# A change to a kernel

A Trainium2 kernel in raw Bass. Each change is traced through the code before it is run; then its result is given, and at the end why.

## The inputs

The reference program's inputs, by name, type and shape:

~~~text
L0_attn_hidden_states: float32 [4, 512, 256]
L0_attn_norm1_w: float32 [256]
L0_attn_in_proj_w: float32 [256, 1288]
L0_attn_conv_w: float32 [768, 4]
L0_attn_conv_b: float32 [768]
L0_attn_dt_bias: float32 [8]
L0_attn_A_log: float32 [8]
L0_attn_D_param: float32 [8]
L0_attn_mixer_norm_w: float32 [512]
L0_attn_out_proj_w: float32 [512, 256]
L0_attn_norm2_w: float32 [256]
L0_attn_gate_w: float32 [256, 704]
L0_attn_up_w: float32 [256, 704]
L0_attn_down_w: float32 [704, 256]
L0_ffn_gate_w: float32 [256, 8]
L0_ffn_w1: float32 [8, 256, 896]
L0_ffn_w2: float32 [8, 896, 256]
L0_ffn_w3: float32 [8, 256, 896]
~~~

## The kernel

This version passes the check below. Parts that the changes do not touch are left out, as marked.

~~~python
from contextlib import ExitStack
import numpy as np
import concourse.bass as bass
from concourse import mybir
P = 128
SEQS, SEQ = 4, 512
TOKENS = SEQS * SEQ
CH = SEQ // P
D = 256
KD = D // P
INNER = 512
HEADS, HD = 8, 64
STATE = 128
CONV = INNER + 2 * STATE
CB = CONV // P
TAPS = 4
PROJ = 2 * INNER + 2 * STATE + HEADS
INTER = 704
JB = -(-INTER // P)
REST = INTER - (JB - 1) * P
assert 2 * REST == P
E, TOP = 8, 2
M = 896
MB = M // P
SQ = 32
HALF = M // 2
TILES = TOKENS * TOP // P + E - 1
LIST = TOKENS // P
SLOT_TILES = E * LIST + TILES - E - LIST + 1
EXPERT = 2 * KD * M + MB * D
EARLY = 2
assert EARLY % 2 == 0 and E % 2 == 0 and TILES % 2 == 1
LN_EPS, RMS_EPS = 1e-5, 1e-6
SERIES = 8
F32 = mybir.dt.float32
I32 = mybir.dt.int32
ALU = mybir.AluOpType
ACT = mybir.ActivationFunctionType
AX = mybir.AxisListType.X
C_ID, C_UPTO, C_AFTER, C_BEFORE, C_ONES = 0, P, 2 * P, 3 * P, 4 * P
C_RANK = 5 * P
C_LISTS = C_RANK + E
C_FULL = C_LISTS + E
C_TILE = C_FULL + LIST
C_ROW = C_TILE + TILES
C_TOKEN = C_ROW + 1
C_POW = C_TOKEN + SEQS * CH
N_CONST = C_POW + 4
V_N1, V_MN, V_N2 = 0, KD, KD + 4
V_CW = V_N2 + KD
V_CB = V_CW + CB * TAPS
V_DTB = V_CB + CB
V_ALOG = V_DTB + HEADS
V_D = V_ALOG + HEADS
N_VEC = V_D + HEADS
# ... lines 56 to 74 left out
    def __init__(self, eng, sem, length):
        self.eng, self.sem, self.length = eng, sem, length
    def start(self, n):
        self.n, self.k = n, 0
    def then(self, ins):
        self.k += 1
        assert self.k <= self.length
        ins.then_inc(self.sem, 1)
        self.eng.wait_ge(self.sem, self.n * self.length + self.k)
    def end(self):
        assert self.k == self.length, (self.k, self.length)
def nth(n, per, k):
    return n * per + (k + 1)
def build(nc, hidden, vecs, consts, empty, in_proj, out_proj, gate_w, up_w, down_w,
          router_w, w1, w2, w3, out):
    xn_rows = nc.dram_tensor("xn_rows", [TOKENS + P, D], F32).ap()
    lists = nc.dram_tensor("lists", [SLOT_TILES * P, 2], F32).ap()
    ctx = ExitStack()
    with ctx:
        def sem(name):
            return ctx.enter_context(nc.semaphore(name))
        COLS = 53200
        big = ctx.enter_context(nc.sbuf_tensor("big", [P, COLS], F32))
        at = [EARLY * EXPERT]
        def cols(*shape):
            n = int(np.prod(shape))
            a = at[0]
            at[0] += n
            assert at[0] <= COLS, at[0]
            v = big[:, a:a + n]
            if len(shape) == 2:
                v = v.rearrange("p (a b) -> p a b", b=shape[1])
            if len(shape) == 3:
                v = v.rearrange("p (a b c) -> p a b c", b=shape[1], c=shape[2])
            return v
# ... lines 110 to 116 left out
        xdt = cols(2, INNER)
        xdtd = cols(2, INNER)
        xsd = cols(2, INNER)
        bg = cols(2, 2 * P)
        gm = cols(2, P)
        mda = cols(2, HEADS * P)
        em = cols(2, HEADS * P)
        yb = cols(2, INNER)
        yTs = cols(4, P)
        st = cols(INNER)
        ab = cols(D)
        junk_y = cols(INNER)
        SOON = at[0] // EXPERT
# ... lines 130 to 141 left out
        dec = cols(3, CH, HEADS)
        dtx, dta, dtu, dtd, dtr, dts, dts2, dtq, dtp, dtl, dtv, dA = (cols(CH, HEADS) for _ in range(12))
# ... lines 144 to 146 left out
        cur_mv = cols(CH, 2)
        st6b = cols(CH, 6)
        mv2 = cols(CH, 2)
        late_end = at[0]
        at[0] = E * EXPERT
        moe_small = at[0]
        xg = cols(2, KD * P)
# ... lines 154 to 191 left out
        tri_upto = cst[:, C_UPTO:C_UPTO + P]
        tri_after = cst[:, C_AFTER:C_AFTER + P]
# ... lines 194 to 197 left out
        ps = ctx.enter_context(nc.psum_tensor("ps", [P, 8 * 512], F32))
        def bank(k, n=1):
            return ps[:, k * 512:(k + n) * 512]
# ... lines 201 to 205 left out
        dt_ps, dt_taken, dt_abs, dt_exp, dA_ready, dec_ps, dec_taken = map(sem, ("dt_ps", "dt_taken", "dt_abs", "dt_exp", "dA_ready", "dec_ps", "dec_taken"))
        xbc_ps, tap_done, conv_taken, xc_ready = map(sem, ("xbc_ps", "tap_done", "conv_taken", "xc_ready"))
        z_ps, z_taken = map(sem, ("z_ps", "z_taken"))
        xs_ps, xs_taken, bg_ps, bg_taken, seg_ps, seg_taken = map(sem, ("xs_ps", "xs_taken", "bg_ps", "bg_taken", "seg_ps", "seg_taken"))
        mda_ready, xdt_ready, xdtd_ready, xsd_ready, em_ready = map(sem, ("mda_ready", "xdt_ready", "xdtd_ready", "xsd_ready", "em_ready"))
        off_ps, off_scaled, y_ps, y_taken, s_ps, s_taken, y3_ready, y4_ready, ssy_ready, ry_ready = map(sem, ("off_ps", "off_scaled", "y_ps", "y_taken", "s_ps", "s_taken", "y3_ready", "y4_ready", "ssy_ready", "ry_ready"))
        yT_ps, yT_taken, o_ps, o_taken, xh_ready, ssh_ready, rh_ready = map(sem, ("yT_ps", "yT_taken", "o_ps", "o_taken", "xh_ready", "ssh_ready", "rh_ready"))
        h2_ready, h2T_ps, h2T0_taken, h2T1_taken = map(sem, ("h2_ready", "h2T_ps", "h2T0_taken", "h2T1_taken"))
# ... lines 214 to 223 left out
        ALL = slice(0, CH)
        HALVES = ((SEQS - 1, slice(0, CH // 2)), (SEQS, slice(CH // 2, CH)))
        def over_seqs(eng, body):
            body(0, False, True)
            with eng.Fori(1, SEQS - 1) as b:
                body(b, True, True)
            body(SEQS - 1, True, False)
        block = ctx.enter_context(nc.Block())
        @block.sync
        def _(sp):
            xv = hidden.rearrange("(t p) d -> p t d", p=P)
            sp.dma_start(x[:, 0:CH, :], xv[:, 0:CH, :]).then_inc(x_first, 16)
            sp.dma_start(cst, consts).then_inc(small_in, 16)
            sp.dma_start(vec, vecs).then_inc(small_in, 16)
            sp.dma_start(win, in_proj.rearrange("(k p) n -> p k n", p=P)).then_inc(win_in, 16)
            sp.dma_start(wout, out_proj.rearrange("(k p) n -> p k n", p=P)).then_inc(wout_in, 16)
            sp.dma_start(x[:, CH:, :], xv[:, CH:, :]).then_inc(x_rest, 16)
            for w, full_part, half_part in ((gate_w, wgate, 0), (up_w, wup, REST)):
                w = w.rearrange("(k p) n -> p k n", p=P)
                sp.dma_start(full_part, w[:, :, 0:INTER - REST]).then_inc(rest_in, 16)
                sp.dma_start(wlast[:, :, half_part:half_part + REST], w[:, :, INTER - REST:INTER]).then_inc(rest_in, 16)
            sp.dma_start(wdown[:, 0:JB - 1, :], down_w[0:(JB - 1) * P, :].rearrange("(k p) n -> p k n", p=P)).then_inc(rest_in, 16)
            sp.dma_start(wdown[P - REST:P, JB - 1, :], down_w[(JB - 1) * P:INTER, :]).then_inc(rest_in, 16)
            sp.dma_start(wr, router_w.rearrange("(k p) n -> p k n", p=P)).then_inc(rest_in, 16)
            sp.dma_start(lists, empty).then_inc(lists_in, 16)
            sp.wait_ge(zeroed, 1)
            sp.dma_start(xn_rows[TOKENS:, :], zero).then_inc(pads_out, 16)
            sp.dma_start(out[TOKENS:, :], zero).then_inc(pads_out, 16)
            def load_expert(e, done):
                a = e * EXPERT
                for w, off in ((w1, 0), (w3, KD * M)):
                    sp.dma_start(big[:, a + off:a + off + KD * M].rearrange("p (k n) -> p k n", k=KD),
                                 w[e].rearrange("(k p) n -> p k n", p=P)).then_inc(done, 16)
                sp.dma_start(big[:, a + 2 * KD * M:a + EXPERT].rearrange("p (k n) -> p k n", k=MB),
                             w2[e].rearrange("(k p) n -> p k n", p=P)).then_inc(done, 16)
            def load_next(e):
                if e > EARLY:
                    sp.wait_ge(expert_in, 48 * (e - EARLY))
                load_expert(e, expert_in)
            for e in range(EARLY):
                load_expert(e, early_in)
            x1_rows = out[0:TOKENS, :].rearrange("(t p) d -> p t d", p=P)
            xn_tiles = xn_rows[0:TOKENS, :].rearrange("(t p) d -> p t d", p=P)
            def body(b, prev, nxt):
                sp.wait_ge(down_taken, nth(b, CH, CH - 1))
                sp.dma_start(x1_rows[:, bass.ds(b * CH, CH), :], x[:, bass.ds(b * CH, CH), :]).then_inc(x1_out, 16)
                sp.wait_ge(xn_ready, nth(b, 1, 0) if nxt else SEQS + 1)
                sp.dma_start(xn_tiles[:, bass.ds(b * CH, CH), :], xn).then_inc(xn_out, 16)
            body(0, False, True)
            with sp.Fori(1, SEQS - 1) as b:
                body(b, True, True)
            sp.wait_ge(o_taken, SEQS * CH)
            sp.wait_ge(ssy_ready, SEQS * CH)
            for e in range(EARLY, SOON):
                load_next(e)
            body(SEQS - 1, True, False)
            sp.wait_ge(x1_out, 16 * SEQS)
            sp.wait_ge(xn_out, 16 * SEQS)
            sp.wait_ge(lg_ps, SEQS + 1)
            sp.wait_ge(rec_out, 16 * CH * TOP * SEQS)
            sp.dma_start(rec0, lists[0:P, :]).then_inc(rec0_in, 16)
            for half in range(2):
                sp.wait_ge(xg_in[half], 16)
            for e in range(SOON, E):
                load_next(e)
            sp.wait_ge(pads_out, 32)
            sp.wait_ge(lists_in, 16)
        @block.tensor
        def _(pe):
            mm = nc.tensor.matmul
            def transposed(out_ap, in_ap, n=P):
                return nc.tensor.transpose(out_ap, in_ap, ident[0:n, 0:n])
# ... lines 296 to 301 left out
            def dt_(n):
                pe.wait_ge(hT0_taken, nth(n, 1, 0))
                pe.wait_ge(hT1_taken, nth(n, 1, 0))
                for t in range(CH):
                    for k in range(KD):
                        last = mm(bank(1)[:, t * HEADS:(t + 1) * HEADS], hT[:, k, t * P:(t + 1) * P],
                                  win[:, k, PROJ - HEADS:PROJ], start=(k == 0), stop=(k == KD - 1))
                last.then_inc(dt_ps, 1)
            def dec_(n):
                pe.wait_ge(dA_ready, nth(n, 1, 0))
                for i, tri in enumerate((tri_after, tri_upto, ones)):
                    last = mm(bank(1)[:, i * CH * HEADS:(i + 1) * CH * HEADS], tri,
                              dA.rearrange("p a b -> p (a b)"), start=True, stop=True)
                last.then_inc(dec_ps, 1)
            def xbc_(n, j):
                if j >= 2:
                    pe.wait_ge(conv_taken, nth(n, CB, j - 2))
                for k in range(KD):
                    last = mm(bank(4 + j % 2), win[:, k, INNER + j * P:INNER + (j + 1) * P], hT[:, k, :],
                              start=(k == 0), stop=(k == KD - 1))
                last.then_inc(xbc_ps, 1)
            def z_(b, t):
                if t >= 2:
                    pe.wait_ge(z_taken, nth(b, CH, t - 2))
                elif t == 1:
                    pe.wait_ge(dec_taken, nth(b, 1, 0))
                for k in range(KD):
                    last = mm(bank(t % 2), hT[:, k, t * P:(t + 1) * P], win[:, k, 0:INNER],
                              start=(k == 0), stop=(k == KD - 1))
                last.then_inc(z_ps, 1)
            def front(b, c, prev):
                l = slice(c * P, (c + 1) * P)
                if c == 0:
                    pe.wait_ge(xc_ready, nth(b, CB, CB - 1))
                    if prev:
                        pe.wait_ge(gate_taken, nth(b - 1, JB, JB - 3))
                        pe.wait_ge(up_taken, nth(b - 1, JB, JB - 3))
                else:
                    pe.wait_ge(xs_taken, nth(b, CH, c - 1))
                for j in range(4):
                    last = transposed(bank(2)[:, j * P:(j + 1) * P], xc[:, j, l])
                last.then_inc(xs_ps, 1)
                if c > 0:
                    pe.wait_ge(bg_taken, nth(b, CH, c - 1))
                transposed(bank(3)[:, 0:P], xc[:, 4, l])
                mm(bank(3)[:, P:2 * P], xc[:, 4, l], xc[:, 5, l], start=True, stop=True).then_inc(bg_ps, 1)
            def seg_(b, c, prev):
                pe.wait_ge(mda_ready, nth(b, CH, c))
                if c > 0:
                    pe.wait_ge(seg_taken, nth(b, CH, c - 1))
                else:
                    pe.wait_ge(conv_taken, nth(b, CB, CB - 1))
                for i in range(2):
                    last = mm(bank(4 + i), tri_after, mda[:, c % 2, i * 512:(i + 1) * 512], start=True, stop=True)
                last.then_inc(seg_ps, 1)
            def back(b, c, prev):
                l = slice(c * P, (c + 1) * P)
                if c == 0:
                    if prev:
                        pe.wait_ge(down_taken, b * CH)
                else:
                    pe.wait_ge(y_taken, nth(b, CH, c - 1))
                    pe.wait_ge(s_taken, nth(b, CH - 1, c - 1))
                    mm(bank(7), xc[:, 5, l], st, start=True, stop=True).then_inc(off_ps, 1)
                pe.wait_ge(em_ready, nth(b, CH, c))
                pe.wait_ge(xdt_ready, nth(b, CH, c))
                for hh in range(HEADS):
                    last = mm(bank(6)[:, hh * HD:(hh + 1) * HD], em[:, c % 2, hh * P:(hh + 1) * P],
                              xdt[:, c % 2, hh * HD:(hh + 1) * HD], start=True, stop=True)
                last.then_inc(y_ps, 1)
                if c < CH - 1:
                    pe.wait_ge(xdtd_ready, nth(b, CH - 1, c))
                    if c == 0 and not prev:
                        pe.wait_ge(z_taken, CH)
                    mm(bank(1), bg[:, c % 2, 0:P], xdtd[:, c % 2, :], start=True, stop=True).then_inc(s_ps, 1)
            def yT_(b, c):
                pe.wait_ge(y4_ready, nth(b, CH, c))
                if c > 0:
                    pe.wait_ge(o_taken, nth(b, CH, c - 1))
                for j in range(4):
                    last = transposed(bank(0)[:, j * P:(j + 1) * P], yb[:, c % 2, j * P:(j + 1) * P])
                last.then_inc(yT_ps, 1)
            def out_(b, c):
                pe.wait_ge(yT_taken, nth(b, CH, c))
                if isinstance(b, int) and b == 0 and c == 0:
                    pe.wait_ge(wout_scaled, 1)
                for k in range(4):
                    last = mm(bank(0)[:, 0:D], yTs[:, k, :], wout[:, k, :], start=(k == 0), stop=(k == 3))
                last.then_inc(o_ps, 1)
# ... lines 391 to 398 left out
            def logits(n, t, b):
                pe.wait_ge(xnT_taken, nth(n, CH, t))
                pe.wait_ge(bg_taken, nth(b, CH, min(t + 1, CH - 1)))
                for k in range(KD):
                    last = mm(bank(3)[:, D + t * E:D + (t + 1) * E], xnT[:, k, :], wr[:, k, :], start=(k == 0), stop=(k == KD - 1))
                if t == CH - 1:
                    last.then_inc(lg_ps, 1)
            def positions(n, ts=ALL):
                pe.wait_ge(sel_ready, nth(n, 1, 0))
                s = sel[:, ts, :].rearrange("p a b -> p (a b)")
                to = slice(ts.start * E, ts.stop * E)
                mm(bank(6)[:, to], tri_before, s, start=True, stop=True)
                mm(bank(6)[:, CH * E:][:, to], ones, s, start=True, stop=True).then_inc(pos_ps, 1)
# ... lines 412 to 428 left out
            def mlp_up(b, j, nxt):
                if isinstance(b, int) and b == 0 and j == 0:
                    pe.wait_ge(rest_in, 16 * 7)
                bk = 2 * (j % 2) if j < JB - 1 else 7
                if j == 0:
                    pe.wait_ge(h2T0_taken, nth(b, 1, 0))
                    pe.wait_ge(h2T1_taken, nth(b, 1, 0))
                    pe.wait_ge(o_taken, nth(b, CH, CH - 1))
                    if nxt:
                        pe.wait_ge(z_taken, nth(b + 1, CH, CH - 1))
                elif 2 <= j < JB - 1:
                    pe.wait_ge(gate_taken, nth(b, JB, j - 2))
                if j == JB - 1:
                    for k in range(KD):
                        last = mm(bank(bk), wlast[:, k, :], h2T[:, k, :], start=(k == 0), stop=(k == KD - 1))
                    last.then_inc(gate_ps, 1)
                    return
                for k in range(KD):
                    last = mm(bank(bk), wgate[:, k, j * P:(j + 1) * P], h2T[:, k, :], start=(k == 0), stop=(k == KD - 1))
                last.then_inc(gate_ps, 1)
                if j >= 2:
                    pe.wait_ge(up_taken, nth(b, JB, j - 2))
                for k in range(KD):
                    last = mm(bank(bk + 1), wup[:, k, j * P:(j + 1) * P], h2T[:, k, :], start=(k == 0), stop=(k == KD - 1))
                last.then_inc(up_ps, 1)
# ... lines 454 to 474 left out
            for t in range(CH):
                xbc_(0, t + 2)
                z_(0, t)
            seg_(0, 0, False)
            front(0, 0, False)
            def body(b, prev, nxt):
                for c in range(CH):
                    if c + 1 < CH:
                        seg_(b, c + 1, prev)
                    if prev and c > 0:
                        logits(b - 1, c - 1, b)
                    if c + 1 < CH:
# ... lines 487 to 500 left out
                if nxt:
                    pe.wait_ge(bg_taken, nth(b, CH, CH - 1))
                    hT_(b + 1)
                yT_(b, CH - 1)
                if nxt:
                    pe.wait_ge(s_taken, nth(b, CH - 1, CH - 2))
                    dt_(b + 1)
                    pe.wait_ge(seg_taken, nth(b, CH, CH - 1))
                    xbc_(b + 1, 0)
                out_(b, CH - 1)
                if nxt:
# ... lines 512 to 530 left out
                else:
                    pe.wait_ge(s_taken, nth(b, CH - 1, CH - 2))
                    pe.wait_ge(bg_taken, nth(b, CH, CH - 1))
                    pe.wait_ge(seg_taken, nth(b, CH, CH - 1))
                for j in range(JB):
                    mlp_up(b, j, nxt)
                    if prev and j == 1:
                        positions(b - 1)
                    if nxt and j == JB - 2:
                        seg_(b + 1, 0, True)
                if nxt:
                    front(b + 1, 0, True)
                for t in range(CH):
# ... lines 544 to 613 left out
        def _(act):
            A = nc.scalar.activation
            act.wait_ge(small_in, 32)
            A(aneg, vec[:, V_ALOG:V_ALOG + HEADS], ACT.Exp).then_inc(aneg_exp, 1)
            def hT0(n):
                act.wait_ge(hT_ps, nth(n, 2, 0))
                A(hT[:, 0, :], bank(2), ACT.Copy, scale=vec[:, V_N1:V_N1 + 1]).then_inc(hT0_taken, 1)
            def dt_e(n):
                act.wait_ge(dt_abs, nth(n, 1, 0))
                A(dtu, dta, ACT.Exp, scale=-1.0).then_inc(dt_exp, 1)
            def dec_e(n):
                act.wait_ge(dec_ps, nth(n, 1, 0))
                A(dec.rearrange("p a b c -> p (a b c)"), bank(1)[:, 0:3 * CH * HEADS], ACT.Exp).then_inc(dec_taken, 1)
            def tap(n, j):
                act.wait_ge(xbc_ps, nth(n, CB, j))
                w = V_CW + j * TAPS + TAPS - 1
                A(xc[:, j, :], bank(4 + j % 2), ACT.Identity, scale=vec[:, w:w + 1],
                  bias=vec[:, V_CB + j:V_CB + j + 1]).then_inc(tap_done, 1)
            def conv_silu(n, j):
                act.wait_ge(conv_taken, nth(n, CB, j))
                A(xc[:, j, :], xc[:, j, :], ACT.Silu).then_inc(xc_ready, 1)
            def decay(b, c):
                act.wait_ge(seg_ps, nth(b, CH, c))
                A(em[:, c % 2, :], bank(4, 2), ACT.Exp).then_inc(seg_taken, 1)
            def front(b, c):
                act.wait_ge(xs_ps, nth(b, CH, c))
                if not (isinstance(b, int) and b == 0 and c == 0):
                    act.wait_ge(xdt_ready, b * CH + c)
                    act.wait_ge(xsd_ready, b * CH + c)
                A(xs, bank(2), ACT.Copy).then_inc(xs_taken, 1)
                act.wait_ge(bg_ps, nth(b, CH, c))
                A(bg[:, c % 2, :], bank(3)[:, 0:2 * P], ACT.Copy).then_inc(bg_taken, 1)
            def x_D(b, c):
                act.wait_ge(xs_taken, nth(b, CH, c))
                if not (isinstance(b, int) and b == 0 and c < 2):
                    act.wait_ge(y_taken, b * CH + c - 1)
                for hh in range(HEADS):
                    q = slice(hh * HD, (hh + 1) * HD)
                    last = A(xsd[:, c % 2, q], xs[:, q], ACT.Copy, scale=vec[:, V_D + hh:V_D + hh + 1])
                last.then_inc(xsd_ready, 1)
            def z_silu(b, t):
                act.wait_ge(z_ps, nth(b, CH, t))
                A(sz[:, t, :], bank(t % 2), ACT.Silu).then_inc(z_taken, 1)
            def yT_copy(b, c):
                act.wait_ge(yT_ps, nth(b, CH, c))
                A(yTs.rearrange("p a b -> p (a b)"), bank(0), ACT.Copy).then_inc(yT_taken, 1)
            def xnT_copy(n, t):
                act.wait_ge(xnT_ps, nth(n, CH, t))
                A(xnT.rearrange("p k n -> p (k n)"), bank(2)[:, 0:D], ACT.Copy).then_inc(xnT_taken, 1)
            def logits_copy(n):
                act.wait_ge(lg_ps, nth(n, 1, 0))
                A(lg.rearrange("p a b -> p (a b)"), bank(3)[:, D:D + CH * E], ACT.Copy).then_inc(lg_taken, 1)
            def square_y(b, c):
                act.wait_ge(y4_ready, nth(b, CH, c))
# ... lines 668 to 686 left out
            conv_silu(0, CB - 1)
            decay(0, 0)
            front(0, 0)
            def body(b, prev, nxt):
                x_D(b, 0)
                for c in range(CH):
                    if c + 1 < CH:
                        decay(b, c + 1)
                        front(b, c + 1)
                    if c >= 1:
                        yT_copy(b, c - 1)
                    if prev:
                        xnT_copy(b - 1, c)
                    if c >= 1:
                        square_y(b, c - 1)
                    if c + 1 < CH:
                        x_D(b, c + 1)
                    if c >= 2:
                        square_h(b, c - 2)
                if prev:
                    logits_copy(b - 1)
                square_h(b, CH - 2)
                if nxt:
                    hT0(b + 1)
                yT_copy(b, CH - 1)
                if nxt:
                    dt_e(b + 1)
                if prev:
                    route_exp(b - 1)
                square_y(b, CH - 1)
                if nxt:
                    tap(b + 1, 0)
                    tap(b + 1, 1)
                square_h(b, CH - 1)
                if nxt:
                    dec_e(b + 1)
                    conv_silu(b + 1, 0)
                    z_silu(b + 1, 0)
                    z_silu(b + 1, 1)
                    tap(b + 1, 2)
                    conv_silu(b + 1, 1)
                    tap(b + 1, 3)
                    z_silu(b + 1, 2)
                    z_silu(b + 1, 3)
                act.wait_ge(h2T_ps, nth(b, 2, 0))
                A(h2T[:, 0, :], bank(6), ACT.Copy, scale=vec[:, V_N2:V_N2 + 1]).then_inc(h2T0_taken, 1)
                if nxt:
                    conv_silu(b + 1, 2)
                    tap(b + 1, 4)
                    conv_silu(b + 1, 3)
                    tap(b + 1, 5)
                for j in range(JB):
                    if nxt and j < 2:
                        conv_silu(b + 1, 4 + j)
                    act.wait_ge(gate_ps, nth(b, JB, j))
                    if j >= 2:
                        act.wait_ge(up_taken, nth(b, JB, j - 2))
                    src, dst = (slice(0, P), slice(0, P)) if j < JB - 1 else (slice(0, REST), slice(P - REST, P))
                    A(sg[dst, j % 2, :], bank(2 * (j % 2) if j < JB - 1 else 7)[src, :], ACT.Silu).then_inc(gate_taken, 1)
                    if nxt and j == JB - 2:
                        decay(b + 1, 0)
                if nxt:
                    front(b + 1, 0)
            over_seqs(act, body)
            for part, (n, ts) in enumerate(HALVES):
                q = slice(ts.start * P, ts.stop * P)
                act.wait_ge(xnT_ps, (SEQS - 1) * CH + 1 + part)
                A(h2T[:, :, q], bank(2, 2).rearrange("p (k n) -> p k n", k=KD)[:, :, q], ACT.Copy).then_inc(xnT_taken, 1)
                act.wait_ge(lg_ps, n + 1)
                A(lg[:, ts, :].rearrange("p a b -> p (a b)"), bank(4 + part)[:, ts.start * E:ts.stop * E], ACT.Copy).then_inc(lg_taken, 1)
                act.wait_ge(route_d, n + 1)
                A(re_[:, ts, :], rd[:, ts, :], ACT.Exp).then_inc(route_e, 1)
# ... lines 759 to 774 left out
        def _(v):
            V = nc.vector
            idle = cols(8)
            def pass_wait(k):
                V.memset(idle[:, k:k + 1], 0.0)
# ... lines 780 to 785 left out
            def ln1_stats(n):
                if isinstance(n, int) and n == 0:
                    v.wait_ge(x_first, 16)
                ln1.start(n)
                for t in range(CH):
                    last = V.bn_stats(st6[:, t, :], x[:, bass.ds(n * CH + t, 1), :].rearrange("p a d -> p (a d)"))
                ln1.then(last)
                pass_wait(0)
                for t in range(CH):
                    last = V.bn_aggr(mv[:, t, :], st6[:, t, :])
                ln1.then(last)
                ln1.end()
                V.tensor_scalar_add(ve, mv[:, :, 1], LN_EPS).then_inc(ln1_var, 1)
# ... lines 799 to 830 left out
            def conv_taps(n, j):
                conv.start(n * CB + j)
                v.wait_ge(tap_done, nth(n, CB, j))
                for s in range(1, TAPS):
                    w = V_CW + j * TAPS + TAPS - 1 - s
                    last = V.scalar_tensor_tensor(xc[:, j, s:SEQ], bank(4 + j % 2)[:, 0:SEQ - s], vec[:, w:w + 1],
                                                  xc[:, j, s:SEQ], ALU.mult, ALU.add)
                    if s < TAPS - 1:
                        conv.then(last)
                conv.end()
                last.then_inc(conv_taken, 1)
            def heads(a):
                return a.rearrange("p (h q) -> p h q", h=HEADS)
            def over_head(a, n=HD):
                return a.unsqueeze(2).to_broadcast([P, HEADS, n])
            def front(b, c):
                v.wait_ge(bg_taken, nth(b, CH, c))
                V.tensor_tensor(gm[:, c % 2, :], bg[:, c % 2, P:2 * P], tri_upto, ALU.mult).then_inc(gm_step, 1)
                v.wait_ge(gm_step, nth(b, CH, c))
                v.wait_ge(seg_taken, nth(b, CH, c))
                V.tensor_tensor(heads(em[:, c % 2, :]), heads(em[:, c % 2, :]),
                                gm[:, c % 2, :].unsqueeze(1).to_broadcast([P, HEADS, P]), ALU.mult).then_inc(em_ready, 1)
            def off(b, c):
                v.wait_ge(off_ps, nth(b, CH - 1, c - 1))
                V.tensor_tensor(heads(yb[:, c % 2, :]), heads(bank(7)), over_head(dec[:, 1, c, :]), ALU.mult).then_inc(off_scaled, 1)
                if c < CH - 1:
                    V.tensor_tensor(heads(st), heads(st), over_head(dec[:, 2, c, :]), ALU.mult).then_inc(s_step, 1)
            def y_(b, c):
                v.wait_ge(y_ps, nth(b, CH, c))
# ... lines 860 to 865 left out
            def state(b, c):
                if c == 0:
                    v.wait_ge(s_ps, nth(b, CH - 1, c))
                    V.tensor_copy(st, bank(1)).then_inc(s_taken, 1)
                elif c < CH - 1:
                    v.wait_ge(s_step, nth(b, CH - 2, c - 1))
                    v.wait_ge(s_ps, nth(b, CH - 1, c))
                    V.tensor_tensor(st, st, bank(1), ALU.add).then_inc(s_taken, 1)
            def decayed_x(b, c):
                v.wait_ge(xdt_ready, nth(b, CH, c))
                if c == 0:
                    v.wait_ge(dec_taken, nth(b, 1, 0))
                V.tensor_tensor(heads(xdtd[:, c % 2, :]), heads(xdt[:, c % 2, :]), over_head(dec[:, 0, c, :]), ALU.mult).then_inc(xdtd_ready, 1)
            def h1_(b, c):
                V.tensor_scalar(ab, x[:, bass.ds(b * CH + c, 1), :].rearrange("p a d -> p (a d)"),
                                cur_mv[:, c, 0:1], cur_rs[:, c:c + 1], ALU.subtract, ALU.mult).then_inc(a_step, 1)
                v.wait_ge(a_step, nth(b, CH, c))
                v.wait_ge(o_ps, nth(b, CH, c))
                v.wait_ge(ry_ready, nth(b, CH, c))
                V.scalar_tensor_tensor(h1[:, c, :], bank(0)[:, 0:D], ry[:, c:c + 1], ab, ALU.mult, ALU.add).then_inc(o_taken, 1)
                v.wait_ge(o_taken, nth(b, CH, c))
                xt = x[:, bass.ds(b * CH + c, 1), :].rearrange("p a d -> p (a d)")
                V.tensor_tensor(xt, xt, h1[:, c, :], ALU.add).then_inc(xh_ready, 1)
# ... lines 889 to 944 left out
            def add_mlp(b, t):
                xt = x[:, bass.ds(b * CH + t, 1), :].rearrange("p a d -> p (a d)")
                v.wait_ge(down_ps, nth(b, CH, t))
                V.tensor_tensor(xt, xt, bank(t % 2)[:, 0:D], ALU.add).then_inc(down_taken, 1)
                v.wait_ge(down_taken, nth(b, CH, t))
                pass_wait(1)
                V.bn_stats(st6b[:, t, :], xt).then_inc(ln2_step, 1)
            def ln2_stats(b, ts, bns, before=0):
                v.wait_ge(ln2_step, b * (CH + 1) + bns + before)
                pass_wait(2)
                for t in range(ts.start, ts.stop):
                    last = V.bn_aggr(mv2[:, t, :], st6b[:, t, :])
                last.then_inc(ln2_step, 1)
                v.wait_ge(ln2_step, b * (CH + 1) + bns + before + 1)
                V.tensor_scalar_add(ve2[:, ts], mv2[:, ts, 1], LN_EPS).then_inc(ln2_var, 1)
# ... lines 960 to 973 left out
                conv_taps(0, j)
            v.wait_ge(x_rest, 16)
            front(0, 0)
            decayed_x(0, 0)
            def body(b, prev, nxt):
                V.tensor_copy(cur_mv, mv)
                V.tensor_copy(cur_rs, rs).then_inc(cur_kept, 1)
# ... lines 981 to 983 left out
                for c in range(CH):
# ... lines 985 to 991 left out
                    state(b, c)
                    if c > 0:
                        h1_(b, c - 1)
                    if c + 1 < CH - 1:
                        decayed_x(b, c + 1)
                    if nxt and c == 0:
                        ln1_stats(b + 1)
                    if nxt and c == 2:
# ... lines 1000 to 1036 left out
                if nxt:
                    front(b + 1, 0)
                    for t in range(CH):
                        add_mlp(b, t)
                        if t == 1:
                            decayed_x(b + 1, 0)
                    ln2_stats(b, ALL, CH)
                else:
                    for part, (n, ts) in enumerate(HALVES):
# ... lines 1046 to 1108 left out
        @block.gpsimd
        def _(g):
            G = nc.gpsimd
            idle = cols(8)
            def pass_wait(k):
                G.tensor_tensor(idle[:, k:k + 1], half[:, 0:1], half[:, 0:1], ALU.add)
            half = cst[:, C_POW:C_POW + 4]
            g_ln1 = Steps(g, pool_ln1, 4)
            def heads(a):
                return a.rearrange("p (h q) -> p h q", h=HEADS)
            def over_head(a, n=HD):
                return a.unsqueeze(2).to_broadcast([P, HEADS, n])
# ... lines 1121 to 1130 left out
                g_ln1.then(G.tensor_tensor(t4b, t4a, half, ALU.pow))
                g_ln1.end()
                G.tensor_tensor(rr, rs, t4b, ALU.mult).then_inc(ln1_r, 1)
            def masked_dA(n, c):
                g.wait_ge(dA_ready, nth(n, 1, 0))
                if not (isinstance(n, int) and n == 0 and c < 2):
                    g.wait_ge(seg_ps, n * CH + c - 1)
                G.tensor_tensor(heads(mda[:, c % 2, :]), tri_upto.unsqueeze(1).to_broadcast([P, HEADS, P]),
                                over_head(dA[:, c, :], P), ALU.mult).then_inc(mda_ready, 1)
            def scaled_x(b, c):
                g.wait_ge(xs_taken, nth(b, CH, c))
                G.tensor_tensor(heads(xdt[:, c % 2, :]), heads(xs), over_head(dtv[:, c, :]), ALU.mult).then_inc(xdt_ready, 1)
            def plus_x_D(b, c):
                g.wait_ge(xsd_ready, nth(b, CH, c))
                g.wait_ge(off_scaled, nth(b, CH - 1, c - 1))
                G.tensor_tensor(yb[:, c % 2, :], yb[:, c % 2, :], xsd[:, c % 2, :], ALU.add).then_inc(y3_ready, 1)
            def gated(b, c):
                g.wait_ge(y_taken, nth(b, CH, c))
# ... lines 1149 to 1151 left out
            def scale_y(b, c):
                g.wait_ge(ssy_ready, nth(b, CH, c))
                pass_wait(1)
                G.tensor_scalar(vy[:, c:c + 1], ssy[:, c:c + 1], 1.0 / INNER, RMS_EPS, ALU.mult, ALU.add).then_inc(pool_ry, 1)
                g.wait_ge(pool_ry, nth(b, CH + 1, c))
                G.tensor_tensor(ry[:, c:c + 1], vy[:, c:c + 1], half[:, 0:1], ALU.pow).then_inc(ry_ready, 1)
            def scatter(n, ts=ALL, slots=slot, recs=rec):
                g.wait_ge(lists_in, 16)
                g.wait_ge(rec_ready, nth(n, 1, 0))
                if not isinstance(n, int):
                    pass_wait(2)
                for t in range(ts.start, ts.stop):
                    for k in range(TOP):
                        G.indirect_dma_start(lists, bass.IndirectOffsetOnAxis(ap=slots[:, t, k:k + 1], axis=0),
                                             recs[:, t, k, :], None).then_inc(rec_out, 16)
# ... lines 1167 to 1169 left out
            for k in range(4):
                last = G.tensor_tensor(wout[:, k, :], wout[:, k, :], vec[:, V_MN + k:V_MN + k + 1].to_broadcast([P, D]), ALU.mult)
            last.then_inc(wout_scaled, 1)
            masked_dA(0, 0)
            masked_dA(0, 1)
            scaled_x(0, 0)
            def body(b, prev, nxt):
                for c in range(CH):
                    if c + 2 < CH:
                        masked_dA(b, c + 2)
                    if c + 1 < CH:
                        scaled_x(b, c + 1)
                    if c > 0:
                        plus_x_D(b, c)
                        scale_y(b, c - 1)
                    gated(b, c)
                    if nxt and c == 1:
                        ln1_scale(b + 1)
                    if nxt and c == 2:
                        rms_scale(b + 1)
                scale_y(b, CH - 1)
                g.wait_ge(ssh_ready, nth(b, CH, CH - 1))
                pass_wait(3)
                G.tensor_scalar(vh, ssh, 1.0 / D, RMS_EPS, ALU.mult, ALU.add).then_inc(pool_ry, 1)
                g.wait_ge(pool_ry, nth(b, CH + 1, CH))
                G.tensor_tensor(rh, vh, half, ALU.pow).then_inc(rh_ready, 1)
                if nxt:
                    masked_dA(b + 1, 0)
                    masked_dA(b + 1, 1)
                if prev:
                    scatter(b - 1)
                if nxt:
                    scaled_x(b + 1, 0)
                for n, ts in ([(b, ALL)] if nxt else HALVES):
                    g.wait_ge(ln2_var, nth(n, 1, 0))
                    G.tensor_tensor(rs2[:, ts], ve2[:, ts], half[:, ts], ALU.pow).then_inc(ln2_r, 1)
            over_seqs(g, body)
# ... lines 1207 to 1255 left out
_VECTORS = ("L0_attn_norm1_w", "L0_attn_mixer_norm_w", "L0_attn_norm2_w")
def kernel(**inputs):
# ... lines 1258 to 1260 left out
    def down_partitions(v):
        return v.reshape(-1, P).T
# ... lines 1263 to 1278 left out
    args = [nc.dram_tensor(k, v.shape, mybir.dt.from_np(v.dtype), kind="ExternalInput").ap() for k, v in arrays.items()]
    out = nc.dram_tensor("out_rows", (TOKENS + P, D), F32, kind="ExternalOutput").ap()
# ... lines 1281 to 1284 left out
~~~

## The check

Each version is built for the chip and then run in the instruction-level simulator with its race detector on. The run must end, and the outputs must be finite and agree with the reference within bounds. A version can fail by a data race, a semaphore race, a deadlock, NaN or inf, wrong values, a read of memory that it has not written, or a refusal by the build. The simulator fills memory that was never written with NaN and refuses most reads of bytes that still belong to an earlier tile. The race detector takes semaphore waits and drains, with what follows from them, as order. Queue order serves between TensorE's matmuls and transposes, except in the row-tile case below; on another engine it does not order a compute instruction's write after an earlier compute instruction's read, whatever the distance. It also counts as data races, when nothing orders them, two engines on one PSUM bank and 32-partition quadrant, reads included; two matmuls from different row tiles of one tiling mode into one bank and quadrant; and two Pool instructions in which different Q7 cores both read or both write the same 16 partitions, the cores being counted from each operand's start partition. A wait on an engine's compute instruction covers its earlier compute instructions. Most reads of SBUF or PSUM bytes last written under another tensor's name are refused, padding included.

## Change 1, to the kernel above

~~~diff
--- before.py
+++ after.py
@@ -89,6 +89,7 @@
           router_w, w1, w2, w3, out):
     xn_rows = nc.dram_tensor("xn_rows", [TOKENS + P, D], F32).ap()
     lists = nc.dram_tensor("lists", [SLOT_TILES * P, 2], F32).ap()
+    cum_rows = nc.dram_tensor("cum_rows", [CH * HEADS, P], F32).ap()
     ctx = ExitStack()
     with ctx:
         def sem(name):
@@ -119,8 +120,7 @@
         xsd = cols(2, INNER)
         bg = cols(2, 2 * P)
         gm = cols(2, P)
-        mda = cols(2, HEADS * P)
-        em = cols(2, HEADS * P)
+        em = cols(CH, HEADS * P)
         yb = cols(2, INNER)
         yTs = cols(4, P)
         st = cols(INNER)
@@ -147,6 +147,8 @@
         cur_mv = cols(CH, 2)
         st6b = cols(CH, 6)
         mv2 = cols(CH, 2)
+        cums = cols(CH, HEADS)
+        cumT = cols(P)
         late_end = at[0]
         at[0] = E * EXPERT
         moe_small = at[0]
@@ -206,8 +208,10 @@
         dt_ps, dt_taken, dt_abs, dt_exp, dA_ready, dec_ps, dec_taken = map(sem, ("dt_ps", "dt_taken", "dt_abs", "dt_exp", "dA_ready", "dec_ps", "dec_taken"))
         xbc_ps, tap_done, conv_taken, xc_ready = map(sem, ("xbc_ps", "tap_done", "conv_taken", "xc_ready"))
         z_ps, z_taken = map(sem, ("z_ps", "z_taken"))
-        xs_ps, xs_taken, bg_ps, bg_taken, seg_ps, seg_taken = map(sem, ("xs_ps", "xs_taken", "bg_ps", "bg_taken", "seg_ps", "seg_taken"))
-        mda_ready, xdt_ready, xdtd_ready, xsd_ready, em_ready = map(sem, ("mda_ready", "xdt_ready", "xdtd_ready", "xsd_ready", "em_ready"))
+        xs_ps, xs_taken, bg_ps, bg_taken = map(sem, ("xs_ps", "xs_taken", "bg_ps", "bg_taken"))
+        cumT_taken, cums_taken, cum_out, apart_step, apart_ready, decays = map(sem, ("cumT_taken", "cums_taken", "cum_out", "apart_step", "apart_ready", "decays"))
+        cum_in = tuple(map(sem, ("cum0_in", "cum1_in", "cum2_in", "cum3_in")))
+        xdt_ready, xdtd_ready, xsd_ready, em_ready = map(sem, ("xdt_ready", "xdtd_ready", "xsd_ready", "em_ready"))
         off_ps, off_scaled, y_ps, y_taken, s_ps, s_taken, y3_ready, y4_ready, ssy_ready, ry_ready = map(sem, ("off_ps", "off_scaled", "y_ps", "y_taken", "s_ps", "s_taken", "y3_ready", "y4_ready", "ssy_ready", "ry_ready"))
         yT_ps, yT_taken, o_ps, o_taken, xh_ready, ssh_ready, rh_ready = map(sem, ("yT_ps", "yT_taken", "o_ps", "o_taken", "xh_ready", "ssh_ready", "rh_ready"))
         h2_ready, h2T_ps, h2T0_taken, h2T1_taken = map(sem, ("h2_ready", "h2T_ps", "h2T0_taken", "h2T1_taken"))
@@ -260,11 +264,23 @@
                 if e > EARLY:
                     sp.wait_ge(expert_in, 48 * (e - EARLY))
                 load_expert(e, expert_in)
+            def spread(n):
+                sp.wait_ge(cumT_taken, nth(n, 1, 0))
+                if not (isinstance(n, int) and n == 0):
+                    sp.wait_ge(y_ps, n * CH)
+                sp.dma_start(cum_rows, cumT[0:CH * HEADS, :]).then_inc(cum_out, 16)
+                sp.wait_ge(cum_out, nth(n, 16, 15))
+                for c in range(CH):
+                    sp.dma_start(em[:, c, :].unsqueeze(1),
+                                 cum_rows[c * HEADS:(c + 1) * HEADS, :].rearrange("(o h) l -> o (h l)", o=1).unsqueeze(0).to_broadcast([P, 1, HEADS * P])).then_inc(cum_in[c], 16)
+            spread(0)
             for e in range(EARLY):
                 load_expert(e, early_in)
             x1_rows = out[0:TOKENS, :].rearrange("(t p) d -> p t d", p=P)
             xn_tiles = xn_rows[0:TOKENS, :].rearrange("(t p) d -> p t d", p=P)
             def body(b, prev, nxt):
+                if nxt:
+                    spread(b + 1)
                 sp.wait_ge(down_taken, nth(b, CH, CH - 1))
                 sp.dma_start(x1_rows[:, bass.ds(b * CH, CH), :], x[:, bass.ds(b * CH, CH), :]).then_inc(x1_out, 16)
                 sp.wait_ge(xn_ready, nth(b, 1, 0) if nxt else SEQS + 1)
@@ -312,7 +328,7 @@
                 for i, tri in enumerate((tri_after, tri_upto, ones)):
                     last = mm(bank(1)[:, i * CH * HEADS:(i + 1) * CH * HEADS], tri,
                               dA.rearrange("p a b -> p (a b)"), start=True, stop=True)
-                last.then_inc(dec_ps, 1)
+                mm(bank(1)[0:CH * HEADS, P:2 * P], dA.rearrange("p a b -> p (a b)"), tri_upto, start=True, stop=True).then_inc(dec_ps, 1)
             def xbc_(n, j):
                 if j >= 2:
                     pe.wait_ge(conv_taken, nth(n, CB, j - 2))
@@ -345,15 +361,6 @@
                     pe.wait_ge(bg_taken, nth(b, CH, c - 1))
                 transposed(bank(3)[:, 0:P], xc[:, 4, l])
                 mm(bank(3)[:, P:2 * P], xc[:, 4, l], xc[:, 5, l], start=True, stop=True).then_inc(bg_ps, 1)
-            def seg_(b, c, prev):
-                pe.wait_ge(mda_ready, nth(b, CH, c))
-                if c > 0:
-                    pe.wait_ge(seg_taken, nth(b, CH, c - 1))
-                else:
-                    pe.wait_ge(conv_taken, nth(b, CB, CB - 1))
-                for i in range(2):
-                    last = mm(bank(4 + i), tri_after, mda[:, c % 2, i * 512:(i + 1) * 512], start=True, stop=True)
-                last.then_inc(seg_ps, 1)
             def back(b, c, prev):
                 l = slice(c * P, (c + 1) * P)
                 if c == 0:
@@ -366,7 +373,7 @@
                 pe.wait_ge(em_ready, nth(b, CH, c))
                 pe.wait_ge(xdt_ready, nth(b, CH, c))
                 for hh in range(HEADS):
-                    last = mm(bank(6)[:, hh * HD:(hh + 1) * HD], em[:, c % 2, hh * P:(hh + 1) * P],
+                    last = mm(bank(6)[:, hh * HD:(hh + 1) * HD], em[:, c, hh * P:(hh + 1) * P],
                               xdt[:, c % 2, hh * HD:(hh + 1) * HD], start=True, stop=True)
                 last.then_inc(y_ps, 1)
                 if c < CH - 1:
@@ -376,13 +383,13 @@
                     mm(bank(1), bg[:, c % 2, 0:P], xdtd[:, c % 2, :], start=True, stop=True).then_inc(s_ps, 1)
             def yT_(b, c):
                 pe.wait_ge(y4_ready, nth(b, CH, c))
-                if c > 0:
-                    pe.wait_ge(o_taken, nth(b, CH, c - 1))
                 for j in range(4):
-                    last = transposed(bank(0)[:, j * P:(j + 1) * P], yb[:, c % 2, j * P:(j + 1) * P])
+                    last = transposed(bank(5)[:, j * P:(j + 1) * P], yb[:, c % 2, j * P:(j + 1) * P])
                 last.then_inc(yT_ps, 1)
             def out_(b, c):
                 pe.wait_ge(yT_taken, nth(b, CH, c))
+                if c > 0:
+                    pe.wait_ge(o_taken, nth(b, CH, c - 1))
                 if isinstance(b, int) and b == 0 and c == 0:
                     pe.wait_ge(wout_scaled, 1)
                 for k in range(4):
@@ -475,12 +482,9 @@
             for t in range(CH):
                 xbc_(0, t + 2)
                 z_(0, t)
-            seg_(0, 0, False)
             front(0, 0, False)
             def body(b, prev, nxt):
                 for c in range(CH):
-                    if c + 1 < CH:
-                        seg_(b, c + 1, prev)
                     if prev and c > 0:
                         logits(b - 1, c - 1, b)
                     if c + 1 < CH:
@@ -505,7 +509,6 @@
                 if nxt:
                     pe.wait_ge(s_taken, nth(b, CH - 1, CH - 2))
                     dt_(b + 1)
-                    pe.wait_ge(seg_taken, nth(b, CH, CH - 1))
                     xbc_(b + 1, 0)
                 out_(b, CH - 1)
                 if nxt:
@@ -531,13 +534,10 @@
                 else:
                     pe.wait_ge(s_taken, nth(b, CH - 1, CH - 2))
                     pe.wait_ge(bg_taken, nth(b, CH, CH - 1))
-                    pe.wait_ge(seg_taken, nth(b, CH, CH - 1))
                 for j in range(JB):
                     mlp_up(b, j, nxt)
                     if prev and j == 1:
                         positions(b - 1)
-                    if nxt and j == JB - 2:
-                        seg_(b + 1, 0, True)
                 if nxt:
                     front(b + 1, 0, True)
                 for t in range(CH):
@@ -623,6 +623,8 @@
                 A(dtu, dta, ACT.Exp, scale=-1.0).then_inc(dt_exp, 1)
             def dec_e(n):
                 act.wait_ge(dec_ps, nth(n, 1, 0))
+                A(cumT[0:CH * HEADS, :], bank(1)[0:CH * HEADS, P:2 * P], ACT.Copy).then_inc(cumT_taken, 1)
+                A(cums.rearrange("p a b -> p (a b)"), bank(1)[:, CH * HEADS:2 * CH * HEADS], ACT.Copy).then_inc(cums_taken, 1)
                 A(dec.rearrange("p a b c -> p (a b c)"), bank(1)[:, 0:3 * CH * HEADS], ACT.Exp).then_inc(dec_taken, 1)
             def tap(n, j):
                 act.wait_ge(xbc_ps, nth(n, CB, j))
@@ -633,8 +635,8 @@
                 act.wait_ge(conv_taken, nth(n, CB, j))
                 A(xc[:, j, :], xc[:, j, :], ACT.Silu).then_inc(xc_ready, 1)
             def decay(b, c):
-                act.wait_ge(seg_ps, nth(b, CH, c))
-                A(em[:, c % 2, :], bank(4, 2), ACT.Exp).then_inc(seg_taken, 1)
+                act.wait_ge(apart_ready, nth(b, CH, c))
+                A(em[:, c, :], em[:, c, :], ACT.Exp).then_inc(decays, 1)
             def front(b, c):
                 act.wait_ge(xs_ps, nth(b, CH, c))
                 if not (isinstance(b, int) and b == 0 and c == 0):
@@ -656,7 +658,7 @@
                 A(sz[:, t, :], bank(t % 2), ACT.Silu).then_inc(z_taken, 1)
             def yT_copy(b, c):
                 act.wait_ge(yT_ps, nth(b, CH, c))
-                A(yTs.rearrange("p a b -> p (a b)"), bank(0), ACT.Copy).then_inc(yT_taken, 1)
+                A(yTs.rearrange("p a b -> p (a b)"), bank(5), ACT.Copy).then_inc(yT_taken, 1)
             def xnT_copy(n, t):
                 act.wait_ge(xnT_ps, nth(n, CH, t))
                 A(xnT.rearrange("p k n -> p (k n)"), bank(2)[:, 0:D], ACT.Copy).then_inc(xnT_taken, 1)
@@ -687,11 +689,12 @@
             conv_silu(0, CB - 1)
             decay(0, 0)
             front(0, 0)
+            for c in range(1, CH):
+                decay(0, c)
             def body(b, prev, nxt):
                 x_D(b, 0)
                 for c in range(CH):
                     if c + 1 < CH:
-                        decay(b, c + 1)
                         front(b, c + 1)
                     if c >= 1:
                         yT_copy(b, c - 1)
@@ -743,10 +746,11 @@
                         act.wait_ge(up_taken, nth(b, JB, j - 2))
                     src, dst = (slice(0, P), slice(0, P)) if j < JB - 1 else (slice(0, REST), slice(P - REST, P))
                     A(sg[dst, j % 2, :], bank(2 * (j % 2) if j < JB - 1 else 7)[src, :], ACT.Silu).then_inc(gate_taken, 1)
-                    if nxt and j == JB - 2:
-                        decay(b + 1, 0)
-                if nxt:
+                if nxt:
+                    decay(b + 1, 0)
                     front(b + 1, 0)
+                    for c in range(1, CH):
+                        decay(b + 1, c)
             over_seqs(act, body)
             for part, (n, ts) in enumerate(HALVES):
                 q = slice(ts.start * P, ts.stop * P)
@@ -847,8 +851,8 @@
                 v.wait_ge(bg_taken, nth(b, CH, c))
                 V.tensor_tensor(gm[:, c % 2, :], bg[:, c % 2, P:2 * P], tri_upto, ALU.mult).then_inc(gm_step, 1)
                 v.wait_ge(gm_step, nth(b, CH, c))
-                v.wait_ge(seg_taken, nth(b, CH, c))
-                V.tensor_tensor(heads(em[:, c % 2, :]), heads(em[:, c % 2, :]),
+                v.wait_ge(decays, nth(b, CH, c))
+                V.tensor_tensor(heads(em[:, c, :]), heads(em[:, c, :]),
                                 gm[:, c % 2, :].unsqueeze(1).to_broadcast([P, HEADS, P]), ALU.mult).then_inc(em_ready, 1)
             def off(b, c):
                 v.wait_ge(off_ps, nth(b, CH - 1, c - 1))
@@ -871,11 +875,6 @@
                     v.wait_ge(s_step, nth(b, CH - 2, c - 1))
                     v.wait_ge(s_ps, nth(b, CH - 1, c))
                     V.tensor_tensor(st, st, bank(1), ALU.add).then_inc(s_taken, 1)
-            def decayed_x(b, c):
-                v.wait_ge(xdt_ready, nth(b, CH, c))
-                if c == 0:
-                    v.wait_ge(dec_taken, nth(b, 1, 0))
-                V.tensor_tensor(heads(xdtd[:, c % 2, :]), heads(xdt[:, c % 2, :]), over_head(dec[:, 0, c, :]), ALU.mult).then_inc(xdtd_ready, 1)
             def h1_(b, c):
                 V.tensor_scalar(ab, x[:, bass.ds(b * CH + c, 1), :].rearrange("p a d -> p (a d)"),
                                 cur_mv[:, c, 0:1], cur_rs[:, c:c + 1], ALU.subtract, ALU.mult).then_inc(a_step, 1)
@@ -974,7 +973,6 @@
                 conv_taps(0, j)
             v.wait_ge(x_rest, 16)
             front(0, 0)
-            decayed_x(0, 0)
             def body(b, prev, nxt):
                 V.tensor_copy(cur_mv, mv)
                 V.tensor_copy(cur_rs, rs).then_inc(cur_kept, 1)
@@ -992,8 +990,6 @@
                     state(b, c)
                     if c > 0:
                         h1_(b, c - 1)
-                    if c + 1 < CH - 1:
-                        decayed_x(b, c + 1)
                     if nxt and c == 0:
                         ln1_stats(b + 1)
                     if nxt and c == 2:
@@ -1038,8 +1034,6 @@
                     front(b + 1, 0)
                     for t in range(CH):
                         add_mlp(b, t)
-                        if t == 1:
-                            decayed_x(b + 1, 0)
                     ln2_stats(b, ALL, CH)
                 else:
                     for part, (n, ts) in enumerate(HALVES):
@@ -1109,7 +1103,7 @@
         @block.gpsimd
         def _(g):
             G = nc.gpsimd
-            idle = cols(8)
+            idle = cols(9)
             def pass_wait(k):
                 G.tensor_tensor(idle[:, k:k + 1], half[:, 0:1], half[:, 0:1], ALU.add)
             half = cst[:, C_POW:C_POW + 4]
@@ -1131,15 +1125,22 @@
                 g_ln1.then(G.tensor_tensor(t4b, t4a, half, ALU.pow))
                 g_ln1.end()
                 G.tensor_tensor(rr, rs, t4b, ALU.mult).then_inc(ln1_r, 1)
-            def masked_dA(n, c):
-                g.wait_ge(dA_ready, nth(n, 1, 0))
-                if not (isinstance(n, int) and n == 0 and c < 2):
-                    g.wait_ge(seg_ps, n * CH + c - 1)
-                G.tensor_tensor(heads(mda[:, c % 2, :]), tri_upto.unsqueeze(1).to_broadcast([P, HEADS, P]),
-                                over_head(dA[:, c, :], P), ALU.mult).then_inc(mda_ready, 1)
+            def apart(n, c):
+                g.wait_ge(cums_taken, nth(n, 1, 0))
+                g.wait_ge(cum_in[c], nth(n, 16, 15))
+                G.tensor_tensor(heads(em[:, c, :]), heads(em[:, c, :]), over_head(cums[:, c, :], P), ALU.subtract).then_inc(apart_step, 1)
+                g.wait_ge(apart_step, nth(n, CH, c))
+                if not isinstance(n, int):
+                    pass_wait(8)
+                G.tensor_scalar(em[:, c, :], em[:, c, :], 0.0, None, ALU.min).then_inc(apart_ready, 1)
             def scaled_x(b, c):
                 g.wait_ge(xs_taken, nth(b, CH, c))
                 G.tensor_tensor(heads(xdt[:, c % 2, :]), heads(xs), over_head(dtv[:, c, :]), ALU.mult).then_inc(xdt_ready, 1)
+            def decayed_x(b, c):
+                g.wait_ge(xdt_ready, nth(b, CH, c))
+                if c == 0:
+                    g.wait_ge(dec_taken, nth(b, 1, 0))
+                G.tensor_tensor(heads(xdtd[:, c % 2, :]), heads(xdt[:, c % 2, :]), over_head(dec[:, 0, c, :]), ALU.mult).then_inc(xdtd_ready, 1)
             def plus_x_D(b, c):
                 g.wait_ge(xsd_ready, nth(b, CH, c))
                 g.wait_ge(off_scaled, nth(b, CH - 1, c - 1))
@@ -1170,15 +1171,16 @@
             for k in range(4):
                 last = G.tensor_tensor(wout[:, k, :], wout[:, k, :], vec[:, V_MN + k:V_MN + k + 1].to_broadcast([P, D]), ALU.mult)
             last.then_inc(wout_scaled, 1)
-            masked_dA(0, 0)
-            masked_dA(0, 1)
+            for c in range(CH):
+                apart(0, c)
             scaled_x(0, 0)
+            decayed_x(0, 0)
             def body(b, prev, nxt):
                 for c in range(CH):
-                    if c + 2 < CH:
-                        masked_dA(b, c + 2)
                     if c + 1 < CH:
                         scaled_x(b, c + 1)
+                    if c + 1 < CH - 1:
+                        decayed_x(b, c + 1)
                     if c > 0:
                         plus_x_D(b, c)
                         scale_y(b, c - 1)
@@ -1194,12 +1196,13 @@
                 g.wait_ge(pool_ry, nth(b, CH + 1, CH))
                 G.tensor_tensor(rh, vh, half, ALU.pow).then_inc(rh_ready, 1)
                 if nxt:
-                    masked_dA(b + 1, 0)
-                    masked_dA(b + 1, 1)
+                    for c in range(CH):
+                        apart(b + 1, c)
                 if prev:
                     scatter(b - 1)
                 if nxt:
                     scaled_x(b + 1, 0)
+                    decayed_x(b + 1, 0)
                 for n, ts in ([(b, ALL)] if nxt else HALVES):
                     g.wait_ge(ln2_var, nth(n, 1, 0))
                     G.tensor_tensor(rs2[:, ts], ve2[:, ts], half[:, ts], ALU.pow).then_inc(ln2_r, 1)
~~~

### Trace

Step 1. Hunks in order.
- DRAM `cum_rows` [32,128] added.
- `mda` goes; `em` becomes `cols(CH, HEADS * P)`.
- `cums` (32 columns) and `cumT` (128) appended before `late_end`.
- Semaphores: `seg_ps`, `seg_taken`, `mda_ready` out; ten in, four of them `cum_in`.
- - SP: `spread(0)` before the early experts, `spread(b + 1)` heading each body with `nxt`.
- PE: a fourth matmul in `dec_` (bank 1, columns 128 to 255); `seg_` removed; `em` indexed by c; `yT_` in bank 5; the `o_taken` wait moves to `out_`; two `seg_taken` waits go.
- ACT: two copies in `dec_e`; `decay` in place; yT copied from bank 5; the decays moved.
- DVE: `decays` waited; `decayed_x` removed.
- Pool: `apart` replaces `masked_dA`; `decayed_x` arrives; `idle` is 9 wide.

Step 2. Mathematics. The fourth matmul gives out[(c h), l] = Σ_k dA[k,(c h)]·tri_upto[k,l], the running sum. Columns 32 to 63 hold the same sum by token, from i=1, `tri_upto`. So `em` becomes cum[l] − cum[s]. For l ≥ s that equals the old sum over s < k ≤ l. For l < s the difference is positive for a negative dA, `ALU.min` with 0.0 makes it 0, exp gives 1, and `gm`, masked by `tri_upto`, zeroes it. Index order holds: row c*8+h goes to `em[:, c, h*P + l]`. Finite and equal up to rounding.

Step 3. Bank 1. Is 0:32 × 128:256 free? The dec outputs end at column 96, and all four matmuls are single `start=True, stop=True` groups on disjoint columns, so clearing the bank's bits loses nothing, by the Trainium skill's PSUM page. `dec_ps` sits on the last one, and matmuls finish in order. All three ACT reads precede the `dec_taken` increment, and `z_(b,1)` waits for that before overwriting bank 1. ScalarE may read PSUM. Closed.

Step 4. `spread` counts. `cum_out` rises 16 per call; the wait is 16, 32, 48, 64 for n=0..3. Each `cum_in[c]` has one DMA per n, and Pool waits 16(n+1). Can a later DMA fill an earlier count? `spread(n)` first waits `y_ps >= n*CH`; y(n-1,3) follows `em_ready`, `decays`, `apart_ready` and hence all four `cum_in` of n-1. One DMA in flight per semaphore, as the Trainium skill's DMA page asks.

Step 5. Memory under `spread`. `cum_rows` is rewritten only after that same chain, so the four broadcast reads are done. `em[:, c, :]` is overwritten after PE's last y matmul of n-1. `cumT` is rewritten by ACT's `dec_e(n+1)`, which follows `decay(n,3)` on ACT; that waits `apart_ready`, behind `cum_in` and thus SP's `cum_out` wait. `cums` has its Pool reads before `apart_ready` too. First reads: all 32 rows of `cumT` are written, all of `cum_rows`, all 1024 columns of each `em` slot. The source is a step-0 broadcast, the destination starts with 128 partitions, and each run is 4 KiB: legal.

Step 6. `apart`. The subtract reads and writes the same pattern, then `apart_step >= n*4+c+1`, then the min. Everything starts at partition 0, so each Q7 core keeps its 16 partitions. `pass_wait(8)` hits column 8 of nine. ACT waits `apart_ready`, DVE waits `decays`, both counted in order c=0..3.

Step 7. `decayed_x` on Pool. Does `scaled_x(b,2)`, writing `xdt` slot 0, race with Pool's own earlier read in `decayed_x(b,0)`? Pool's queue alone does not order that. It waits `xs_taken(b,2)`, behind PE's `front(b,2)`; `back(b,0)` waits `xdtd_ready(b,0)`. That needs `back(b,0)` ahead of `front(b,2)` on PE; the call lines are left out, but ACT's write of `bg` slot 0 in `front(b,2)`, after `bg_ps(b,2)`, needs the same order against the s matmul of chunk 0. The same edge protects `xdtd` slot 0 from overwrite by `decayed_x(b,2)`. For chunk 3 the pair is `xs_taken(b,3)` and `xdtd_ready(b,1)`. For b+1, slot 0 follows `xs_taken(b+1,0)`, after `back(b,2)`.

Step 8. `dec`. Pool waits `dec_taken` at c=0. ACT's `dec_e(b+1)` waits `dec_ps(b+1)`; that matmul follows `back(b,2)`, which waited `xdtd_ready(b,2)`, so Pool's reads are over. DVE lost its own `dec_taken` wait: `off(b,c)` waits `off_ps`, and on PE that follows the s matmul of chunk 0, whose `xdtd_ready` implies `dec_taken`. Closed by that chain.

Step 9. Bank 5. Before `yT_(b,0)` its users are tap and conv for j=5. `seg_` used to wait for `conv_taken(b,5)`; now `front(b,0)` waits `xc_ready(b,5)`, and `conv_silu` waits `conv_taken`. That also frees bank 4 for `xbc_(b+1,0)`. Between chunks, is ACT's copy of c-1 finished? The old `yT_(b,c)` waited `o_taken(b,c-1)`, impossible unless `out_(b,c-1)` was already ahead on PE, and `out_` waits `yT_taken(b,c-1)`. At the end `xbc_(b+1,0)` takes bank 4 only; j=1 falls in the left-out lines after `out_(b,3)`. Printed MLP, hT, positions and down banks are 0 to 3, 6 and 7.

Step 10. Bank 0. `out_(b,c)` waits `o_taken(b,c-1)` itself. For c=0, `back(b,0)` waits `down_taken`, or `z_taken` 4 when b=0. `yTs` is rewritten after `yT_ps(b,c)`, behind `out_(b,c-1)`.

Step 11. Cycles. SP reaches `spread(b+1)` before waiting `down_taken(b)`, which matters because DVE runs `front(b+1,0)` before `add_mlp`. Pool's `apart(b+1)` comes after `rh_ready` and before the `ln2_var` wait. ACT needs `apart_ready` only after the gate loop. For n=0 SP has already issued `win`, `wout`, `x` and the rest, and Pool has scaled `wout`. Nothing points back.

Step 12. Space and reuse. `em` and `mda` together took 4096 columns, as `em` now does alone, so `SOON` stays. Growth is 160 late columns and one idle column; the total cannot be formed. Expert loads over `em` follow `o_taken` of 16, behind every y matmul.

Step 13. No fault was found. The riskiest new access is Pool's write of `xdtd` slot 0 against PE's s matmul two chunks earlier, closed by `g.wait_ge(xs_taken, nth(b, CH, c))` in `scaled_x`. What remains is the unseen space headroom and the left-out PE lines. The forecast is a pass.

Verdict before the run: it passes the check (chance of passing: 80 in 100).

### Result

The version passed the check. It also gave the right result on a Trainium2 chip.

## Why change 1 passed

A near version produced NaN or inf:

~~~text
NonfiniteError: dt.float32@big_set+25872:[[53200, 128], [1, 1024]]_acted has 14404 nonfinite elements, 10.9893798828125%
~~~

From that version to this one:

~~~diff
--- before.py
+++ after.py
@@ -210,5 +210,5 @@
         z_ps, z_taken = map(sem, ("z_ps", "z_taken"))
         xs_ps, xs_taken, bg_ps, bg_taken = map(sem, ("xs_ps", "xs_taken", "bg_ps", "bg_taken"))
-        cumT_taken, cums_taken, cum_out, apart_ready, decays = map(sem, ("cumT_taken", "cums_taken", "cum_out", "apart_ready", "decays"))
+        cumT_taken, cums_taken, cum_out, apart_step, apart_ready, decays = map(sem, ("cumT_taken", "cums_taken", "cum_out", "apart_step", "apart_ready", "decays"))
         cum_in = tuple(map(sem, ("cum0_in", "cum1_in", "cum2_in", "cum3_in")))
         xdt_ready, xdtd_ready, xsd_ready, em_ready = map(sem, ("xdt_ready", "xdtd_ready", "xsd_ready", "em_ready"))
@@ -853,6 +853,6 @@
                 v.wait_ge(gm_step, nth(b, CH, c))
                 v.wait_ge(decays, nth(b, CH, c))
-                V.scalar_tensor_tensor(heads(em[:, c, :]), heads(em[:, c, :]), 1.0,
-                                       gm[:, c % 2, :].unsqueeze(1).to_broadcast([P, HEADS, P]), ALU.min, ALU.mult).then_inc(em_ready, 1)
+                V.tensor_tensor(heads(em[:, c, :]), heads(em[:, c, :]),
+                                gm[:, c % 2, :].unsqueeze(1).to_broadcast([P, HEADS, P]), ALU.mult).then_inc(em_ready, 1)
             def off(b, c):
                 v.wait_ge(off_ps, nth(b, CH - 1, c - 1))
@@ -1104,5 +1104,5 @@
         def _(g):
             G = nc.gpsimd
-            idle = cols(8)
+            idle = cols(9)
             def pass_wait(k):
                 G.tensor_tensor(idle[:, k:k + 1], half[:, 0:1], half[:, 0:1], ALU.add)
@@ -1129,5 +1129,9 @@
                 g.wait_ge(cums_taken, nth(n, 1, 0))
                 g.wait_ge(cum_in[c], nth(n, 16, 15))
-                G.tensor_tensor(heads(em[:, c, :]), heads(em[:, c, :]), over_head(cums[:, c, :], P), ALU.subtract).then_inc(apart_ready, 1)
+                G.tensor_tensor(heads(em[:, c, :]), heads(em[:, c, :]), over_head(cums[:, c, :], P), ALU.subtract).then_inc(apart_step, 1)
+                g.wait_ge(apart_step, nth(n, CH, c))
+                if not isinstance(n, int):
+                    pass_wait(8)
+                G.tensor_scalar(em[:, c, :], em[:, c, :], 0.0, None, ALU.min).then_inc(apart_ready, 1)
             def scaled_x(b, c):
                 g.wait_ge(xs_taken, nth(b, CH, c))
~~~

Every `em` slot now holds cum[l] − cum[s] for all pairs, also those with l < s, where the sum falls with l if `dA` is negative and the difference is positive. The old matmul of `tri_after` against `dA` masked by `tri_upto` summed no term for such a pair, so its exponent was 0. The place most easily broken is therefore the exponential. The line that keeps it finite is `G.tensor_scalar(em[:, c, :], em[:, c, :], 0.0, None, ALU.min)`, which comes before `A(em[:, c, :], em[:, c, :], ACT.Exp)`: unwanted exponents become 0, exp gives 1, and `gm`, masked by `tri_upto`, multiplies it by zero. Pairs with l ≥ s are already at most 0 up to rounding.

The near version clamped only afterwards on DVE, with `1.0` and `ALU.min`. Its message reports 14404 nonfinite elements in a 128 by 1024 activation output, 10.99% of 131072. That is likely one `em` slot after Exp: large positive differences overflowed. The rule comes from the message: an activation result that is not finite fails, whatever a later instruction makes of it. What the near version gives on a chip was not run. The wait on `apart_step` orders the added minimum after the subtract.

The trace in hindsight. Step 2 decided it: it places `ALU.min` with 0.0 ahead of exp and lets `gm` zero the pairs with l < s. It does not mention that exp of the unclamped difference overflows, and step 13 names the `xdtd` overwrite as riskiest instead. Steps 7 and 9 rest partly on left-out PE call lines: the order of `back(b,0)` and `front(b,2)`, inferred from the `bg` slots, and the place of j=1 after `out_(b,3)`. Step 12 left the space total open; the accepted build settles it, and the passing check raised no race on those orders.

To carry over. When a masked sum before an exponential becomes a difference of running sums, check the sign of the entries that the mask used to zero, and that the clamp stands before the exponential: a later minimum or zero mask does not undo an activation result the check already refuses.
